# A change to a kernel

A Trainium2 kernel in raw Bass. Each change is traced through the code before it is run; then its result is given, and at the end why.

## The reference

~~~python
import numpy as np
import jax
import jax.numpy as jnp
def _softmax(x, axis=-1):
    return jax.nn.softmax(x, axis=axis)
def _gelu(x):
    return jax.nn.gelu(x, approximate=True)
def _silu(x):
    return jax.nn.silu(x)
def _sigmoid(x):
    return jax.nn.sigmoid(x)
def _layernorm(x, axis=-1, eps=1e-05):
    m = jnp.mean(x, axis=axis, keepdims=True)
    v = jnp.var(x, axis=axis, keepdims=True)
    return (x - m) / jnp.sqrt(v + eps)
def _scatter_add(tgt, idx, src, axis=0):
    return tgt.at[idx].add(src)
def _segment_sum(src, seg, n):
    return jax.ops.segment_sum(src, seg, n)
kernel_name = 'mk_adj_resnorm_d1_adj_r2_32e0d1'
def setup_inputs(seed: int=0):
    np.random.seed(seed)
    _w = jnp.asarray
    def _rec_inputs():
        import jax
        import jax.numpy as jnp
        _gk = jax.random.key(seed)
        x = -8.776e-05 + 1 * jax.random.normal(jax.random.fold_in(_gk, 1), (8192, 128), jnp.float32)
        _a = jax.random.bernoulli(jax.random.fold_in(_gk, 2), 0.000244141, (8192, 8192))
        _a = jnp.logical_or(_a, jnp.eye(8192, dtype=bool))
        _af = _a.astype(jnp.float32)
        _af = _af * jax.random.uniform(jax.random.fold_in(_gk, 3), (8192, 8192), jnp.float32, 0.05, 1)
        adj = _af
        return (x, adj)
    x, adj = _rec_inputs()
    def _L0_gnn_setup():
        import jax, jax.numpy as jnp
        import numpy as np
        N = 10000
        D = 128
        F = 128
        K = F // 8
        key = jax.random.key(seed)
        k1, k2, k3, k4, k5 = jax.random.split(key, 5)
        h = jax.random.normal(k1, (N, D), dtype=jnp.float32)
        adj = jax.random.uniform(k2, (N, N), dtype=jnp.float32)
        W1 = jax.random.normal(k3, (D, K), dtype=jnp.float32) * 0.05
        W2 = jax.random.normal(k4, (K, D, F), dtype=jnp.float32) * 0.05
        b = jax.random.normal(k5, (K, F), dtype=jnp.float32) * 0.05
        return {'h': h, 'adj': adj, 'W1': W1, 'W2': W2, 'b': b}
    _L0_gnn_all = _L0_gnn_setup()
    _L0_gnn_in = {k: v for k, v in _L0_gnn_all.items() if k in ('W1', 'W2', 'b')}
    del _L0_gnn_all
    return {'x': x, 'adj': adj, 'L0_gnn_W1': _L0_gnn_in['W1'], 'L0_gnn_W2': _L0_gnn_in['W2'], 'L0_gnn_b': _L0_gnn_in['b']}
def reference(x, adj, L0_gnn_W1, L0_gnn_W2, L0_gnn_b):
    import jax
    import jax.numpy as jnp
    def _L0_gnn_ref(h, adj, W1, W2, b):
        import jax, jax.numpy as jnp
        import numpy as np
        N = 10000
        D = 128
        F = 128
        K = F // 8
        node = h @ W1
        hw = jnp.einsum('nc,kcf->nkf', h, W2)
        x = jnp.einsum('nk,nkf->nf', node, hw)
        x = adj @ x
        x = x + node @ b
        return jax.nn.relu(x)
    x = _layernorm(x + _L0_gnn_ref(x, adj, L0_gnn_W1, L0_gnn_W2, L0_gnn_b), axis=-1)
    return x
_drawn_inputs = setup_inputs
def setup_inputs(seed=0):
    import zlib
    import numpy as np
    out = dict(_drawn_inputs(seed))
    spreads = {}
    factors = {}
    for name, (base, spread) in spreads.items():
        noise = np.random.default_rng([zlib.crc32(name.encode()), seed]).standard_normal(out[name].shape)
        drawn = base * np.exp(spread * noise) if base else spread * noise
        out[name] = jnp.asarray(drawn.astype(out[name].dtype))
    for name, factor in factors.items():
        out[name] = (out[name] * factor).astype(out[name].dtype)
    return out
~~~

## The kernel

This version passes the check below.

~~~python
from contextlib import ExitStack
import concourse.bass as bass
from concourse import mybir
F32 = mybir.dt.float32
F32R = mybir.dt.float32r
ALU = mybir.AluOpType
ACT = mybir.ActivationFunctionType
P = 128
SQ = 32
NG = P // SQ
ROWS = 512
RG = ROWS // SQ
QT = ROWS // P
COLS = 1024
GC = COLS // NG
TC = COLS // P
HT = TC // 2
SPLIT = 5
LOP = 4
NATIVE = TC - SPLIT
ARING = 4
TRING = 2
SRING = 8
EPS = 1e-05
def graph_norm_kernel(nc, x, adj, W1, W2, b, out):
    N, D = x.shape
    K, _, F = W2.shape
    CH = N // COLS
    NB = N // ROWS
    KB = 512 // F
    KG = K // KB
    ORDER = (0, 2, 1, 3)
    KA = K // 2
    KV = K - KA
    SUMS = 2
    FOLDS = 2
    assert D == P and F == P and N % COLS == 0 and NB % 2 == 0
    assert KG == len(ORDER) and KA == 8 and LOP == SPLIT - 1
    assert (SPLIT * CH) % SRING == 0 and CH % ARING == 0 and CH % TRING == 0
    adj_v = adj.rearrange("(n r i) (c g j) -> n c g i r j", r=RG, i=SQ, c=CH, g=NG)
    x_cols = x.rearrange("(c g t i) d -> c g i t d", g=NG, t=TC, i=SQ)
    x_rows = x.rearrange("(n q p) d -> n p q d", q=QT, p=P)
    out_rows = out.rearrange("(n q p) d -> n p q d", q=QT, p=P)
    node_dram = nc.dram_tensor("node_transposed", [K, N], F32).ap()
    node_store_v = node_dram.rearrange("k (c g h i) -> c h k g i", g=NG, h=2, i=HT * SQ)
    node_load_v = node_dram.rearrange("k (n i) -> n k i", i=ROWS)
    with ExitStack() as ctx:
        def sem(name):
            return ctx.enter_context(nc.semaphore(name))
        def sb(name, shape, dtype=F32, scope=ctx):
            return scope.enter_context(nc.sbuf_tensor(name, shape, dtype))
        a_ring = sb("a_ring", [P, ARING, RG, GC])
        mix_hi = sb("mix_hi", [P, CH, SPLIT, F], F32R)
        mix_lo = sb("mix_lo", [P, CH, SPLIT, F], F32R)
        mix_f32 = sb("mix_f32", [P, CH, NATIVE, F])
        b_sb = sb("b_sb", [K, F])
        ones = sb("ones", [P, P])
        ident = sb("ident", [P, P])
        eps_sb = sb("eps_sb", [P, 1])
        nodeT = sb("nodeT", [K, 2, NG, HT * SQ])
        node_blk = sb("node_blk", [K, 2, ROWS])
        x_blk = sb("x_blk", [P, 2, QT, D])
        relu_sb = sb("relu_sb", [P, ROWS])
        y_sb = sb("y_sb", [P, QT, F])
        o_sb = sb("o_sb", [P, QT, F])
        stats = sb("stats", [P, QT, 6])
        mv = sb("mv", [P, QT, 2])
        std = sb("std", [P, QT])
        rstd = sb("rstd", [P, QT])
        with ExitStack() as early:
            w2_hi = sb("w2_hi", [P, K, F], F32R, early)
            w2_lo = sb("w2_lo", [P, K, F], F32R, early)
            w1_sb = sb("w1_sb", [P, K], scope=early)
            xc = sb("xc", [P, 2, HT, D], scope=early)
            xT = sb("xT", [P, 2, HT, P], scope=early)
            xT_hi = sb("xT_hi", [P, 2, HT, P], F32R, early)
            xT_lo = sb("xT_lo", [P, 2, HT, P], F32R, early)
            node = sb("node", [P, 2, HT, K], scope=early)
            scaled = sb("scaled", [P, 2, KA, F], scope=early)
            w2_sb = scaled[:].rearrange("p s k f -> p (s k) f")
            folded_sum = sb("folded_sum", [P, 2, 2, F], scope=early)
            part = sb("part", [P, 2, 2, F], scope=early)
            mix_raw = sb("mix_raw", [P, SPLIT, F], scope=early)
        hi_ring = sb("hi_ring", [P, SRING, ROWS], F32R)
        lo_ring = sb("lo_ring", [P, SRING, ROWS], F32R)
        t_ring = [sb(f"t_ring{s}", [P, TC, ROWS]) for s in reversed(range(TRING))][::-1]
        bank = [ctx.enter_context(nc.psum_tensor(f"bank{i}", [P, 512], F32)) for i in range(7)]
        acc = bank[0:2]
        prod = bank[0:4]
        turned_x = bank[4]
        node_ps = bank[5]
        nodeT_ps = bank[6]
        turned_o = bank[6]
        w1_in = sem("w1_in")
        w2_in = sem("w2_in")
        ones_set = sem("ones_set")
        ident_set = sem("ident_set")
        w2_hi_done = sem("w2_hi_done")
        w2_lo_done = sem("w2_lo_done")
        x_in = [sem(f"x_in{h}") for h in range(2)]
        x_turned = sem("x_turned")
        xT_copied = sem("xT_copied")
        xT_hi_done = sem("xT_hi_done")
        xT_lo_done = sem("xT_lo_done")
        node_done = sem("node_done")
        nodeT_copied = sem("nodeT_copied")
        node_copied = sem("node_copied")
        node_stored = [sem(f"node_stored{h}") for h in range(2)]
        prod_done = sem("prod_done")
        scaled_done = sem("scaled_done")
        folded = sem("folded")
        added = sem("added")
        summed = sem("summed")
        mix_lo_done = sem("mix_lo_done")
        mix_hi_done = sem("mix_hi_done")
        a_in = [sem(f"a_in{s}") for s in range(ARING)]
        transposed = sem("transposed")
        hi_done = sem("hi_done")
        lo_pool = sem("lo_pool")
        lo_dve = sem("lo_dve")
        native_used = sem("native_used")
        split_used = sem("split_used")
        node_in = [sem(f"node_in{s}") for s in range(2)]
        xb_in = [sem(f"xb_in{s}") for s in range(2)]
        acc_done = sem("acc_done")
        relu_done = sem("relu_done")
        o_turned = sem("o_turned")
        y_done = sem("y_done")
        stats_done = sem("stats_done")
        mv_done = sem("mv_done")
        std_done = sem("std_done")
        rstd_done = sem("rstd_done")
        normed = sem("normed")
        out_stored = sem("out_stored")
        UPC = 2
        def load_adj(eng, blk, c, groups):
            s = c % ARING
            for g in groups:
                eng.dma_start(a_ring[SQ * g:SQ * (g + 1), s], adj_v[blk, c, g]).then_inc(a_in[s], 16)
        def load_x_chunk(eng, c):
            for h in range(2):
                for g in range(NG):
                    eng.dma_start(xc[SQ * g:SQ * (g + 1), h],
                                  x_cols[c, g, :, HT * h:HT * (h + 1), :]).then_inc(x_in[h], 16)
        def next_chunk(blk, c):
            return (blk, c + ARING) if c + ARING < CH else (blk + 1, c + ARING - CH)
        TILES = TC * CH
        block = ctx.enter_context(nc.Block())
        @block.sync
        def _(sp):
            load_x_chunk(sp, 0)
            sp.dma_start(w1_sb[:], W1).then_inc(w1_in, 16)
            sp.dma_start(w2_sb, W2.rearrange("k c f -> c k f")).then_inc(w2_in, 16)
            sp.dma_start(b_sb[:], b).then_inc(w2_in, 16)
            def store_node(c, h):
                sp.wait_ge(nodeT_copied, 2 * c + h + 1)
                sp.dma_start(node_store_v[c, h], nodeT[:, h]).then_inc(node_stored[h], 16)
            def turn_over(c):
                sp.wait_ge(x_turned, 2 * c)
                load_x_chunk(sp, c)
                for h in range(2):
                    store_node(c - 1, h)
            turn_over(1)
            for c in range(ARING):
                load_adj(sp, 0, c, (0, 1))
            with sp.Fori(2, CH) as c:
                turn_over(c)
            for h in range(2):
                store_node(CH - 1, h)
            for h in range(2):
                sp.wait_ge(node_stored[h], 16 * CH)
            def store_out(blk):
                sp.wait_ge(normed, blk + 1)
                sp.dma_start(out_rows[blk], o_sb[:]).then_inc(out_stored, 16)
            def step(blk, par, first, last):
                for c in range(CH):
                    if not (last and c + ARING >= CH):
                        sp.wait_ge(transposed, UPC * (CH * blk + c + 1))
                        load_adj(sp, *next_chunk(blk, c), (0, 1))
                    if c == 0:
                        if not first:
                            sp.wait_ge(acc_done, blk - 1)
                        sp.dma_start(node_blk[:, par], node_load_v[blk]).then_inc(node_in[par], 16)
                    if c == 3:
                        if not first:
                            sp.wait_ge(y_done, blk - 1)
                        sp.dma_start(x_blk[:, par], x_rows[blk]).then_inc(xb_in[par], 16)
                    if c == CH - 1 and not (first and par == 0):
                        store_out(blk - 1)
            for par in range(2):
                step(par, par, True, False)
            with sp.Fori(1, NB // 2 - 1) as pair:
                for par in range(2):
                    step(2 * pair + par, par, False, False)
            for par in range(2):
                step(NB - 2 + par, par, False, par == 1)
            store_out(NB - 1)
            sp.wait_ge(out_stored, 16 * NB)
        @block.gpsimd
        def _(pool):
            nc.gpsimd.memset(eps_sb[:], EPS)
            nc.gpsimd.memset(ones[:], 1.0).then_inc(ones_set, 1)
            pool.wait_ge(ones_set, 1)
            nc.gpsimd.affine_select(out=ident[:], in_=ones[:], compare_op=ALU.is_equal, fill=0.0, base=0,
                                    pattern=[[-1, P]], channel_multiplier=1).then_inc(ident_set, 1)
            def lo_of_x(c, h, first):
                u = 2 * c + h
                pool.wait_ge(xT_hi_done, u + 1)
                if not first:
                    pool.wait_ge(prod_done, KG * HT * (u - 1))
                nc.gpsimd.tensor_tensor(xT_lo[:, h], xT[:, h], xT_hi[:, h], ALU.subtract).then_inc(xT_lo_done, 1)
            def fold(c, t, first):
                tile = TC * c + t
                par = t % 2
                sc = scaled[:, par]
                pool.wait_ge(scaled_done, KA * (tile + 1))
                nc.gpsimd.tensor_tensor(sc[:, 0:4], sc[:, 0:4], sc[:, 4:8], ALU.add).then_inc(folded, 1)
                pool.wait_ge(folded, FOLDS * tile + 1)
                if not (first and t < 2):
                    pool.wait_ge(summed, SUMS * (tile - 1))
                nc.gpsimd.tensor_tensor(folded_sum[:, par], sc[:, 0:2], sc[:, 2:4], ALU.add).then_inc(folded, 1)
            def lo_of_mix(c, t0, t1):
                pool.wait_ge(mix_hi_done, c + 1)
                nc.gpsimd.tensor_tensor(mix_lo[:, c, t0:t1], mix_raw[:, t0:t1], mix_hi[:, c, t0:t1],
                                        ALU.subtract).then_inc(mix_lo_done, 1)
            def fold_chunk(c, first, last):
                for t in range(TC):
                    if t % HT == 1 and not (last and t > HT):
                        h = 1 - t // HT
                        lo_of_x(c + t // HT, h, first and h == 1)
                    fold(c, t, first)
                    if t == TC - 2:
                        lo_of_mix(c, 0, 2)
                lo_of_mix(c, 2, SPLIT)
            lo_of_x(0, 0, True)
            fold_chunk(0, True, False)
            with pool.Fori(1, CH - 1) as c:
                fold_chunk(c, False, False)
            fold_chunk(CH - 1, False, True)
            pool.wait_ge(summed, SUMS * TILES)
            pool.wait_ge(mix_lo_done, 2 * CH)
            def step(blk):
                for c in range(CH):
                    for t in range(LOP):
                        u = CH * blk + c
                        i = SPLIT * u + t
                        s = (SPLIT * c + t) % SRING
                        pool.wait_ge(hi_done, i + 1)
                        if not (isinstance(i, int) and i < SRING):
                            pool.wait_ge(split_used, i - SRING + 1)
                        nc.gpsimd.tensor_tensor(lo_ring[:, s], t_ring[c % TRING][:, t], hi_ring[:, s],
                                                ALU.subtract).then_inc(lo_pool, 1)
            step(0)
            with pool.Fori(1, NB) as blk:
                step(blk)
        @block.scalar
        def _(act):
            def copy_x(c, h, first):
                u = 2 * c + h
                act.wait_ge(x_turned, u + 1)
                if not first:
                    act.wait_ge(prod_done, KG * HT * (u - 1))
                    act.wait_ge(xT_lo_done, u - 1)
                nc.scalar.copy(xT[:, h].rearrange("p t n -> p (t n)"), turned_x[:]).then_inc(xT_copied, 1)
            def hi_of_x(c, h):
                act.wait_ge(xT_copied, 2 * c + h + 1)
                nc.scalar.copy(xT_hi[:, h], xT[:, h]).then_inc(xT_hi_done, 1)
            def copy_node(c, h, first):
                u = 2 * c + h
                act.wait_ge(node_done, u + 1)
                if not first:
                    act.wait_ge(scaled_done, KA * HT * (u - 1))
                    act.wait_ge(added, KV * HT * (u - 1))
                nc.scalar.copy(node[:, h].rearrange("p t k -> p (t k)"),
                               node_ps[:, 0:HT * K]).then_inc(node_copied, 1)
            def copy_nodeT(c, h, first):
                act.wait_ge(node_done, 2 * c + h + 1)
                if not first:
                    act.wait_ge(node_stored[h], 16 * c)
                nc.scalar.copy(nodeT[:, h].rearrange("k g (t i) -> k t g i", t=HT),
                               nodeT_ps[0:K, :].rearrange("k (t g i) -> k t g i", t=HT, g=NG)
                               ).then_inc(nodeT_copied, 1)
            def hi_of_mix(c):
                act.wait_ge(summed, SUMS * (TC * c + SPLIT))
                nc.scalar.copy(mix_hi[:, c], mix_raw[:]).then_inc(mix_hi_done, 1)
            def scale_bank(c, t, q, first):
                tile = TC * c + t
                h, par = t // HT, t % 2
                if t % HT == 0:
                    act.wait_ge(node_copied, 2 * c + h + 1)
                if first and t == 0:
                    act.wait_ge(w2_lo_done, KG)
                if not (first and t < 2):
                    act.wait_ge(folded, FOLDS * (tile - 1))
                act.wait_ge(prod_done, KG * tile + ORDER.index(q) + 1)
                for k in range(KB * q, KB * (q + 1)):
                    nc.scalar.activation(scaled[:, par, k], prod[q][:, F * (k % KB):F * (k % KB + 1)],
                                         ACT.Copy, scale=node[:, h, t % HT, k:k + 1]).then_inc(scaled_done, 1)
            def scale_chunk(c, first, last):
                for t in range(TC):
                    scale_bank(c, t, 0, first)
                    h = 1 - t // HT
                    nxt = (c + t // HT, h)
                    more = not (last and h == 0)
                    other = first and h == 1
                    if more and t % HT == 1:
                        hi_of_x(*nxt)
                    if more and t % HT == 2:
                        copy_node(*nxt, other)
                    if more and t % HT == 3:
                        copy_nodeT(*nxt, other)
                    scale_bank(c, t, 1, first)
                    if more and t % HT == 0:
                        copy_x(*nxt, other)
                    if t == SPLIT + 1:
                        hi_of_mix(c)
            copy_x(0, 0, True)
            hi_of_x(0, 0)
            act.wait_ge(w2_in, 32)
            for q in ORDER:
                nc.scalar.copy(w2_hi[:, KB * q:KB * (q + 1)], w2_sb[:, KB * q:KB * (q + 1)]).then_inc(w2_hi_done, 1)
            copy_node(0, 0, True)
            copy_nodeT(0, 0, True)
            scale_chunk(0, True, False)
            for c in range(ARING):
                load_adj(act, 0, c, (2, 3))
            with act.Fori(1, CH - 1) as c:
                scale_chunk(c, False, False)
            scale_chunk(CH - 1, False, True)
            act.wait_ge(summed, SUMS * TILES)
            act.wait_ge(mix_lo_done, 2 * CH)
            def relu(blk, par):
                act.wait_ge(acc_done, blk + 1)
                act.wait_ge(o_turned, blk)
                nc.scalar.activation(relu_sb[:], acc[par][:], ACT.Relu).then_inc(relu_done, 1)
            def deviation(blk):
                act.wait_ge(mv_done, QT * (blk + 1))
                act.wait_ge(rstd_done, blk)
                nc.scalar.activation(std[:], mv[:, :, 1], ACT.Sqrt, bias=eps_sb[:]).then_inc(std_done, 1)
            def step(blk, par, first, last):
                for c in range(CH):
                    u = CH * blk + c
                    act.wait_ge(transposed, UPC * (u + 1))
                    if not (last and c + ARING >= CH):
                        load_adj(act, *next_chunk(blk, c), (2, 3))
                    for t in range(SPLIT):
                        i = SPLIT * u + t
                        s = (SPLIT * c + t) % SRING
                        if not (isinstance(i, int) and i < SRING):
                            act.wait_ge(split_used, i - SRING + 1)
                        nc.scalar.copy(hi_ring[:, s], t_ring[c % TRING][:, t]).then_inc(hi_done, 1)
                    if c == 1 and not (first and par == 0):
                        relu(blk - 1, 1 - par)
                    if c == 4 and not (first and par == 0):
                        deviation(blk - 1)
            for par in range(2):
                step(par, par, True, False)
            with act.Fori(1, NB // 2 - 1) as pair:
                for par in range(2):
                    step(2 * pair + par, par, False, False)
            for par in range(2):
                step(NB - 2 + par, par, False, par == 1)
            relu(NB - 1, 1)
            deviation(NB - 1)
        @block.vector
        def _(dve):
            def transpose(u, c, h):
                if not (isinstance(u, int) and u < TRING):
                    if h == 1:
                        dve.wait_ge(hi_done, SPLIT * (u - TRING + 1))
                        dve.wait_ge(lo_pool, LOP * (u - TRING + 1))
                        dve.wait_ge(lo_dve, u - TRING + 1)
                    else:
                        dve.wait_ge(native_used, u - TRING + 1)
                tiles = slice(SPLIT, TC) if h == 0 else slice(0, SPLIT)
                src = a_ring[:, c % ARING].rearrange("p r (t i) -> p t r i", i=SQ)[:, tiles]
                nc.vector.transpose(t_ring[c % TRING][:, tiles].rearrange("p t (r i) -> p t r i", i=SQ), src
                                    ).then_inc(transposed, 1)
            def combine(c, t, first):
                tile = TC * c + t
                h, par = t // HT, t % 2
                if not (first and t < 2):
                    dve.wait_ge(summed, SUMS * (tile - 1))
                for n in range(KV):
                    k = KA + n
                    if k % KB == 0:
                        dve.wait_ge(prod_done, KG * tile + ORDER.index(k // KB) + 1)
                    if not (first and t == 0 and n < 2):
                        dve.wait_ge(added, KV * tile + n - 1)
                    src = prod[k // KB][:, F * (k % KB):F * (k % KB + 1)]
                    factor = node[:, h, t % HT, k:k + 1]
                    dst = part[:, par, n % 2]
                    if n < 2:
                        ins = nc.vector.tensor_scalar(dst, src, factor, None, ALU.mult)
                    else:
                        ins = nc.vector.scalar_tensor_tensor(out=dst, in0=src, scalar=factor, in1=dst,
                                                             op0=ALU.mult, op1=ALU.add)
                    ins.then_inc(added, 1)
                    if not (first and t == 0):
                        last_c, last_t = (c, t - 1) if t else (c - 1, TC - 1)
                        if n == KB - 1:
                            join(last_c, last_t)
                        if n == KB + 1:
                            complete(last_c, last_t)
            def join(c, t):
                tile = TC * c + t
                dve.wait_ge(added, KV * (tile + 1))
                dve.wait_ge(folded, FOLDS * (tile + 1))
                nc.vector.tensor_tensor(part[:, t % 2], part[:, t % 2], folded_sum[:, t % 2],
                                        ALU.add).then_inc(summed, 1)
            def complete(c, t):
                dve.wait_ge(summed, SUMS * (TC * c + t) + 1)
                dst = mix_raw[:, t] if t < SPLIT else mix_f32[:, c, t - SPLIT]
                nc.vector.tensor_tensor(dst, part[:, t % 2, 0], part[:, t % 2, 1], ALU.add).then_inc(summed, 1)
            def combine_chunk(c, first, last):
                for t in range(TC):
                    if t % HT == 0:
                        dve.wait_ge(node_copied, 2 * c + t // HT + 1)
                    if t == 1 and not first:
                        dve.wait_ge(mix_lo_done, 2 * c)
                    combine(c, t, first)
                    if last and t in (2, 5):
                        if t == 2:
                            dve.wait_ge(a_in[0], 16 * NG)
                        transpose(0, 0, t // 3)
            for n, q in enumerate(ORDER):
                dve.wait_ge(w2_hi_done, n + 1)
                w = slice(KB * q, KB * (q + 1))
                nc.vector.tensor_tensor(w2_lo[:, w], w2_sb[:, w], w2_hi[:, w], ALU.subtract).then_inc(w2_lo_done, 1)
            combine_chunk(0, True, False)
            with dve.Fori(1, CH - 1) as c:
                combine_chunk(c, False, False)
            combine_chunk(CH - 1, False, True)
            join(CH - 1, TC - 1)
            complete(CH - 1, TC - 1)
            dve.wait_ge(summed, SUMS * TILES)
            dve.wait_ge(mix_lo_done, 2 * CH)
            def lo_part(u, c):
                i = SPLIT * u + LOP
                s = (SPLIT * c + LOP) % SRING
                dve.wait_ge(hi_done, i + 1)
                if not (isinstance(i, int) and i < SRING):
                    dve.wait_ge(split_used, i - SRING + 1)
                nc.vector.tensor_tensor(lo_ring[:, s], t_ring[c % TRING][:, LOP], hi_ring[:, s],
                                        ALU.subtract).then_inc(lo_dve, 1)
            def finish(pair, par, stage):
                blk = 2 * pair + par
                if stage == 0:
                    dve.wait_ge(o_turned, blk + 1)
                    dve.wait_ge(xb_in[par], 16 * (pair + 1))
                    nc.vector.tensor_tensor(y_sb[:].rearrange("p q f -> p (q f)"), turned_o[:],
                                            x_blk[:, par].rearrange("p q f -> p (q f)"), ALU.add
                                            ).then_inc(y_done, 1)
                if stage == 1:
                    dve.wait_ge(y_done, blk + 1)
                    for q in range(QT):
                        nc.vector.bn_stats(stats[:, q], y_sb[:, q]).then_inc(stats_done, 1)
                if stage == 2:
                    for q in range(QT):
                        nc.vector.bn_aggr(mv[:, q], stats[:, q]).then_inc(mv_done, 1)
                if stage == 3:
                    dve.wait_ge(std_done, blk + 1)
                    nc.vector.reciprocal(rstd[:], std[:]).then_inc(rstd_done, 1)
                if stage == 4:
                    dve.wait_ge(rstd_done, blk + 1)
                    dve.wait_ge(out_stored, 16 * blk)
                    for q in range(QT):
                        ins = nc.vector.tensor_scalar(o_sb[:, q], y_sb[:, q], mv[:, q, 0:1],
                                                      rstd[:, q:q + 1], ALU.subtract, ALU.mult)
                    ins.then_inc(normed, 1)
            def before_variances(blk):
                dve.wait_ge(stats_done, QT * (blk + 1))
                dve.wait_ge(std_done, blk)
            STAGE_AT = {8: 0, 9: 1, 10: 2, 12: 3, 14: 4}
            def step(pair, par, first):
                blk = 2 * pair + par
                for c in range(CH):
                    u = CH * blk + c
                    early = first and c == 0
                    dve.wait_ge(a_in[c % ARING], 16 * NG * (CH // ARING * blk + c // ARING + 1))
                    for h in range(2):
                        stage = STAGE_AT.get(UPC * c + h)
                        if stage == 2 and not first:
                            before_variances(blk - 1)
                        if not early:
                            transpose(u, c, h)
                        if stage is not None and not first:
                            finish(pair - 1 + par, 1 - par, stage)
                    if not (first and c == 0):
                        lo_part(u - 1, (c - 1) % CH)
            for par in range(2):
                step(0, par, par == 0)
            with dve.Fori(1, NB // 2) as pair:
                for par in range(2):
                    step(pair, par, False)
            lo_part(NB * CH - 1, CH - 1)
            for stage in range(5):
                if stage == 2:
                    before_variances(NB - 1)
                finish(NB // 2 - 1, 1, stage)
        @block.tensor
        def _(pe):
            def turn_x(c, h):
                u = 2 * c + h
                pe.wait_ge(x_in[h], 16 * NG * (c + 1))
                pe.wait_ge(xT_copied, u)
                for t in range(HT):
                    ins = nc.tensor.transpose(turned_x[:, P * t:P * (t + 1)], xc[:, h, t], ident[:])
                ins.then_inc(x_turned, 1)
            def make_node(c, h):
                u = 2 * c + h
                pe.wait_ge(xT_copied, u + 1)
                pe.wait_ge(node_copied, u)
                pe.wait_ge(nodeT_copied, u)
                nc.tensor.matmul(nodeT_ps[0:K, :], w1_sb[:], xT[:, h].rearrange("p t n -> p (t n)"),
                                 start=True, stop=True)
                for t in range(HT):
                    ins = nc.tensor.matmul(node_ps[:, K * t:K * (t + 1)], xT[:, h, t], w1_sb[:],
                                           start=True, stop=True)
                ins.then_inc(node_done, 1)
            def products(c, t, first):
                h = t // HT
                if t % HT == 0:
                    pe.wait_ge(xT_hi_done, 2 * c + h + 1)
                    pe.wait_ge(xT_lo_done, 2 * c + h + 1)
                hi, lo = xT_hi[:, h, t % HT], xT_lo[:, h, t % HT]
                for n, q in enumerate(ORDER):
                    if first and t == 0:
                        pe.wait_ge(w2_lo_done, n + 1)
                    elif q < KG // 2:
                        pe.wait_ge(scaled_done, KA * (TC * c + t - 1) + KB * (q + 1))
                    else:
                        pe.wait_ge(added, KV * (TC * c + t - 1) + KB * (q - KG // 2 + 1))
                    w = slice(KB * q, KB * (q + 1))
                    w_hi = w2_hi[:, w].rearrange("p k f -> p (k f)")
                    w_lo = w2_lo[:, w].rearrange("p k f -> p (k f)")
                    nc.tensor.matmul(prod[q][:], lo, w_hi, start=True, stop=False)
                    nc.tensor.matmul(prod[q][:], hi, w_lo, start=False, stop=False)
                    nc.tensor.matmul(prod[q][:], hi, w_hi, start=False, stop=True).then_inc(prod_done, 1)
            def mix_chunk(c, first, last):
                for t in range(TC):
                    products(c, t, first)
                    h = 1 - t // HT
                    if not (last and h == 0):
                        if t % HT == 0:
                            turn_x(c + t // HT, h)
                        if t % HT == 1:
                            make_node(c + t // HT, h)
            pe.wait_ge(ident_set, 1)
            turn_x(0, 0)
            pe.wait_ge(w1_in, 16)
            make_node(0, 0)
            mix_chunk(0, True, False)
            with pe.Fori(1, CH - 1) as c:
                mix_chunk(c, False, False)
            mix_chunk(CH - 1, False, True)
            pe.wait_ge(summed, SUMS * TILES)
            pe.wait_ge(mix_lo_done, 2 * CH)
            def turn_result(blk):
                pe.wait_ge(relu_done, blk + 1)
                pe.wait_ge(y_done, blk)
                for q in range(QT):
                    ins = nc.tensor.transpose(turned_o[:, P * q:P * (q + 1)], relu_sb[:, P * q:P * (q + 1)],
                                              ident[:])
                ins.then_inc(o_turned, 1)
            def step(pair, par, first):
                blk = 2 * pair + par
                if not first:
                    pe.wait_ge(relu_done, blk - 1)
                sums = acc[par][:]
                for c in range(CH):
                    u = CH * blk + c
                    pe.wait_ge(transposed, UPC * u + 1)
                    for t in range(SPLIT, TC):
                        ins = nc.tensor.matmul(sums, mix_f32[:, c, t - SPLIT], t_ring[c % TRING][:, t],
                                               start=(c == 0 and t == SPLIT), stop=False)
                    ins.then_inc(native_used, 1)
                    for t in range(SPLIT):
                        s = (SPLIT * c + t) % SRING
                        pe.wait_ge(hi_done, SPLIT * u + t + 1)
                        if t < LOP:
                            pe.wait_ge(lo_pool, LOP * u + t + 1)
                        else:
                            pe.wait_ge(lo_dve, u + 1)
                        nc.tensor.matmul(sums, mix_lo[:, c, t], hi_ring[:, s], start=False, stop=False)
                        nc.tensor.matmul(sums, mix_hi[:, c, t], lo_ring[:, s], start=False, stop=False)
                        nc.tensor.matmul(sums, mix_hi[:, c, t], hi_ring[:, s], start=False, stop=False
                                         ).then_inc(split_used, 1)
                    if c == 1 and not (first and par == 0):
                        turn_result(blk - 1)
                pe.wait_ge(node_in[par], 16 * (pair + 1))
                nc.tensor.matmul(sums, b_sb[:], node_blk[:, par], start=False, stop=True
                                 ).then_inc(acc_done, 1)
            for par in range(2):
                step(0, par, True)
            with pe.Fori(1, NB // 2) as pair:
                for par in range(2):
                    step(pair, par, False)
            turn_result(NB - 1)
def kernel(x, adj, L0_gnn_W1, L0_gnn_W2, L0_gnn_b):
    import numpy as np
    import concourse.bacc as bacc
    from concourse.bass_utils import run_bass_kernel_spmd
    nc = bacc.Bacc("TRN2", target_bir_lowering=False, num_devices=1)
    arrays = {"x": x, "adj": adj, "W1": L0_gnn_W1, "W2": L0_gnn_W2, "b": L0_gnn_b}
    arrays = {name: np.ascontiguousarray(a) for name, a in arrays.items()}
    ins = [nc.dram_tensor(name, a.shape, mybir.dt.from_np(a.dtype), kind="ExternalInput").ap()
           for name, a in arrays.items()]
    out = nc.dram_tensor("out", x.shape, F32, kind="ExternalOutput").ap()
    graph_norm_kernel(nc, *ins, out)
    return run_bass_kernel_spmd(nc, [arrays], core_ids=[0]).results[0]["out"]
~~~

## The check

Each version is built for the chip and then run in the instruction-level simulator with its race detector on. The run must end, and the outputs must be finite and agree with the reference within bounds. A version can fail by a data race, a semaphore race, a deadlock, NaN or inf, wrong values, a read of memory that it has not written, or a refusal by the build. The simulator fills memory that was never written with NaN and refuses most reads of bytes that still belong to an earlier tile.

## Change 1, to the kernel above

~~~diff
--- before.py
+++ after.py
@@ -35,6 +35,8 @@
     SUMS = 2
     FOLDS = 2
     assert D == P and F == P and N % COLS == 0 and NB % 2 == 0
+    TERMS = 3
+    assert TERMS * K <= P and 2 * K == SQ and TC * K == P
     assert KG == len(ORDER) and KA == 8 and LOP == SPLIT - 1
     assert (SPLIT * CH) % SRING == 0 and CH % ARING == 0 and CH % TRING == 0
     adj_v = adj.rearrange("(n r i) (c g j) -> n c g i r j", r=RG, i=SQ, c=CH, g=NG)
@@ -42,7 +44,7 @@
     x_rows = x.rearrange("(n q p) d -> n p q d", q=QT, p=P)
     out_rows = out.rearrange("(n q p) d -> n p q d", q=QT, p=P)
     node_dram = nc.dram_tensor("node_transposed", [K, N], F32).ap()
-    node_store_v = node_dram.rearrange("k (c g h i) -> c h k g i", g=NG, h=2, i=HT * SQ)
+    node_store_v = node_dram.rearrange("k (c g t i) -> c t k g i", g=NG, t=TC, i=SQ)
     node_load_v = node_dram.rearrange("k (n i) -> n k i", i=ROWS)
     with ExitStack() as ctx:
         def sem(name):
@@ -53,12 +55,14 @@
         mix_hi = sb("mix_hi", [P, CH, SPLIT, F], F32R)
         mix_lo = sb("mix_lo", [P, CH, SPLIT, F], F32R)
         mix_f32 = sb("mix_f32", [P, CH, NATIVE, F])
-        b_sb = sb("b_sb", [K, F])
+        b_sb = sb("b_sb", [TERMS * K, F])
+        b_parts = sb("b_parts", [TERMS * K, F], F32R)
         ones = sb("ones", [P, P])
         ident = sb("ident", [P, P])
         eps_sb = sb("eps_sb", [P, 1])
-        nodeT = sb("nodeT", [K, 2, NG, HT * SQ])
-        node_blk = sb("node_blk", [K, 2, ROWS])
+        nodeT = sb("nodeT", [TC * K, P])
+        node_blk = sb("node_blk", [TERMS * K, ROWS])
+        node_parts = sb("node_parts", [TERMS * K, ROWS], F32R)
         x_blk = sb("x_blk", [P, 2, QT, D])
         relu_sb = sb("relu_sb", [P, ROWS])
         y_sb = sb("y_sb", [P, QT, F])
@@ -93,6 +97,9 @@
         turned_o = bank[6]
         w1_in = sem("w1_in")
         w2_in = sem("w2_in")
+        b_in = sem("b_in")
+        b_hi_done = sem("b_hi_done")
+        b_lo_done = sem("b_lo_done")
         ones_set = sem("ones_set")
         ident_set = sem("ident_set")
         w2_hi_done = sem("w2_hi_done")
@@ -103,9 +110,10 @@
         xT_hi_done = sem("xT_hi_done")
         xT_lo_done = sem("xT_lo_done")
         node_done = sem("node_done")
+        node_turned = sem("node_turned")
         nodeT_copied = sem("nodeT_copied")
         node_copied = sem("node_copied")
-        node_stored = [sem(f"node_stored{h}") for h in range(2)]
+        node_stored = sem("node_stored")
         prod_done = sem("prod_done")
         scaled_done = sem("scaled_done")
         folded = sem("folded")
@@ -120,7 +128,9 @@
         lo_dve = sem("lo_dve")
         native_used = sem("native_used")
         split_used = sem("split_used")
-        node_in = [sem(f"node_in{s}") for s in range(2)]
+        node_in = sem("node_in")
+        node_hi_done = sem("node_hi_done")
+        node_lo_done = sem("node_lo_done")
         xb_in = [sem(f"xb_in{s}") for s in range(2)]
         acc_done = sem("acc_done")
         relu_done = sem("relu_done")
@@ -132,6 +142,8 @@
         rstd_done = sem("rstd_done")
         normed = sem("normed")
         out_stored = sem("out_stored")
+        TURN_AT = 3
+        NODE_AT = 3
         UPC = 2
         def load_adj(eng, blk, c, groups):
             s = c % ARING
@@ -151,24 +163,24 @@
             load_x_chunk(sp, 0)
             sp.dma_start(w1_sb[:], W1).then_inc(w1_in, 16)
             sp.dma_start(w2_sb, W2.rearrange("k c f -> c k f")).then_inc(w2_in, 16)
-            sp.dma_start(b_sb[:], b).then_inc(w2_in, 16)
-            def store_node(c, h):
-                sp.wait_ge(nodeT_copied, 2 * c + h + 1)
-                sp.dma_start(node_store_v[c, h], nodeT[:, h]).then_inc(node_stored[h], 16)
+            for term in range(TERMS):
+                sp.dma_start(b_sb[K * term:K * (term + 1)], b).then_inc(b_in, 16)
+            def store_node(c):
+                sp.wait_ge(nodeT_copied, c + 1)
+                for t in range(TC):
+                    sp.dma_start(node_store_v[c, t], nodeT[K * t:K * (t + 1)].rearrange(
+                        "k (g i) -> k g i", g=NG)).then_inc(node_stored, 16)
             def turn_over(c):
                 sp.wait_ge(x_turned, 2 * c)
                 load_x_chunk(sp, c)
-                for h in range(2):
-                    store_node(c - 1, h)
+                store_node(c - 1)
             turn_over(1)
             for c in range(ARING):
                 load_adj(sp, 0, c, (0, 1))
             with sp.Fori(2, CH) as c:
                 turn_over(c)
-            for h in range(2):
-                store_node(CH - 1, h)
-            for h in range(2):
-                sp.wait_ge(node_stored[h], 16 * CH)
+            store_node(CH - 1)
+            sp.wait_ge(node_stored, 16 * TC * CH)
             def store_out(blk):
                 sp.wait_ge(normed, blk + 1)
                 sp.dma_start(out_rows[blk], o_sb[:]).then_inc(out_stored, 16)
@@ -178,9 +190,9 @@
                         sp.wait_ge(transposed, UPC * (CH * blk + c + 1))
                         load_adj(sp, *next_chunk(blk, c), (0, 1))
                     if c == 0:
-                        if not first:
-                            sp.wait_ge(acc_done, blk - 1)
-                        sp.dma_start(node_blk[:, par], node_load_v[blk]).then_inc(node_in[par], 16)
+                        sp.wait_ge(node_lo_done, blk)
+                        for term in range(TERMS):
+                            sp.dma_start(node_blk[K * term:K * (term + 1)], node_load_v[blk]).then_inc(node_in, 16)
                     if c == 3:
                         if not first:
                             sp.wait_ge(y_done, blk - 1)
@@ -250,6 +262,10 @@
                             pool.wait_ge(split_used, i - SRING + 1)
                         nc.gpsimd.tensor_tensor(lo_ring[:, s], t_ring[c % TRING][:, t], hi_ring[:, s],
                                                 ALU.subtract).then_inc(lo_pool, 1)
+                    if c == NODE_AT:
+                        pool.wait_ge(node_hi_done, blk + 1)
+                        nc.gpsimd.tensor_tensor(node_parts[0:K], node_blk[0:K], node_parts[0:K],
+                                                ALU.subtract).then_inc(node_lo_done, 1)
             step(0)
             with pool.Fori(1, NB) as blk:
                 step(blk)
@@ -269,17 +285,16 @@
                 u = 2 * c + h
                 act.wait_ge(node_done, u + 1)
                 if not first:
+                    if h == 0:
+                        act.wait_ge(node_turned, c)
                     act.wait_ge(scaled_done, KA * HT * (u - 1))
                     act.wait_ge(added, KV * HT * (u - 1))
                 nc.scalar.copy(node[:, h].rearrange("p t k -> p (t k)"),
                                node_ps[:, 0:HT * K]).then_inc(node_copied, 1)
-            def copy_nodeT(c, h, first):
-                act.wait_ge(node_done, 2 * c + h + 1)
-                if not first:
-                    act.wait_ge(node_stored[h], 16 * c)
-                nc.scalar.copy(nodeT[:, h].rearrange("k g (t i) -> k t g i", t=HT),
-                               nodeT_ps[0:K, :].rearrange("k (t g i) -> k t g i", t=HT, g=NG)
-                               ).then_inc(nodeT_copied, 1)
+            def copy_nodeT(c):
+                act.wait_ge(node_turned, c + 1)
+                act.wait_ge(node_stored, 16 * TC * c)
+                nc.scalar.copy(nodeT[:], nodeT_ps[:, 0:P]).then_inc(nodeT_copied, 1)
             def hi_of_mix(c):
                 act.wait_ge(summed, SUMS * (TC * c + SPLIT))
                 nc.scalar.copy(mix_hi[:, c], mix_raw[:]).then_inc(mix_hi_done, 1)
@@ -307,8 +322,8 @@
                         hi_of_x(*nxt)
                     if more and t % HT == 2:
                         copy_node(*nxt, other)
-                    if more and t % HT == 3:
-                        copy_nodeT(*nxt, other)
+                    if t == TURN_AT + 1:
+                        copy_nodeT(c)
                     scale_bank(c, t, 1, first)
                     if more and t % HT == 0:
                         copy_x(*nxt, other)
@@ -316,11 +331,12 @@
                         hi_of_mix(c)
             copy_x(0, 0, True)
             hi_of_x(0, 0)
-            act.wait_ge(w2_in, 32)
+            act.wait_ge(w2_in, 16)
             for q in ORDER:
                 nc.scalar.copy(w2_hi[:, KB * q:KB * (q + 1)], w2_sb[:, KB * q:KB * (q + 1)]).then_inc(w2_hi_done, 1)
             copy_node(0, 0, True)
-            copy_nodeT(0, 0, True)
+            act.wait_ge(b_in, 16 * TERMS)
+            nc.scalar.copy(b_parts[:], b_sb[:]).then_inc(b_hi_done, 1)
             scale_chunk(0, True, False)
             for c in range(ARING):
                 load_adj(act, 0, c, (2, 3))
@@ -351,6 +367,10 @@
                         nc.scalar.copy(hi_ring[:, s], t_ring[c % TRING][:, t]).then_inc(hi_done, 1)
                     if c == 1 and not (first and par == 0):
                         relu(blk - 1, 1 - par)
+                    if c == NODE_AT:
+                        act.wait_ge(node_in, 16 * TERMS * (blk + 1))
+                        act.wait_ge(acc_done, blk)
+                        nc.scalar.copy(node_parts[:], node_blk[:]).then_inc(node_hi_done, 1)
                     if c == 4 and not (first and par == 0):
                         deviation(blk - 1)
             for par in range(2):
@@ -427,6 +447,9 @@
                 dve.wait_ge(w2_hi_done, n + 1)
                 w = slice(KB * q, KB * (q + 1))
                 nc.vector.tensor_tensor(w2_lo[:, w], w2_sb[:, w], w2_hi[:, w], ALU.subtract).then_inc(w2_lo_done, 1)
+            dve.wait_ge(b_hi_done, 1)
+            rest = slice(K * (TERMS - 1), K * TERMS)
+            nc.vector.tensor_tensor(b_parts[rest], b_sb[rest], b_parts[rest], ALU.subtract).then_inc(b_lo_done, 1)
             combine_chunk(0, True, False)
             with dve.Fori(1, CH - 1) as c:
                 combine_chunk(c, False, False)
@@ -511,13 +534,15 @@
                 u = 2 * c + h
                 pe.wait_ge(xT_copied, u + 1)
                 pe.wait_ge(node_copied, u)
-                pe.wait_ge(nodeT_copied, u)
-                nc.tensor.matmul(nodeT_ps[0:K, :], w1_sb[:], xT[:, h].rearrange("p t n -> p (t n)"),
-                                 start=True, stop=True)
                 for t in range(HT):
                     ins = nc.tensor.matmul(node_ps[:, K * t:K * (t + 1)], xT[:, h, t], w1_sb[:],
                                            start=True, stop=True)
                 ins.then_inc(node_done, 1)
+            def turn_node(c):
+                pe.wait_ge(node_copied, 2 * c + 2)
+                pe.wait_ge(nodeT_copied, c)
+                nc.tensor.transpose(nodeT_ps[:, 0:P], node[:].rearrange("p h t k -> p (h t k)"), ident[:]
+                                    ).then_inc(node_turned, 1)
             def products(c, t, first):
                 h = t // HT
                 if t % HT == 0:
@@ -546,6 +571,8 @@
                             turn_x(c + t // HT, h)
                         if t % HT == 1:
                             make_node(c + t // HT, h)
+                    if t == TURN_AT:
+                        turn_node(c)
             pe.wait_ge(ident_set, 1)
             turn_x(0, 0)
             pe.wait_ge(w1_in, 16)
@@ -554,6 +581,7 @@
             with pe.Fori(1, CH - 1) as c:
                 mix_chunk(c, False, False)
             mix_chunk(CH - 1, False, True)
+            pe.wait_ge(b_lo_done, 1)
             pe.wait_ge(summed, SUMS * TILES)
             pe.wait_ge(mix_lo_done, 2 * CH)
             def turn_result(blk):
@@ -588,9 +616,8 @@
                                          ).then_inc(split_used, 1)
                     if c == 1 and not (first and par == 0):
                         turn_result(blk - 1)
-                pe.wait_ge(node_in[par], 16 * (pair + 1))
-                nc.tensor.matmul(sums, b_sb[:], node_blk[:, par], start=False, stop=True
-                                 ).then_inc(acc_done, 1)
+                pe.wait_ge(node_lo_done, blk + 1)
+                nc.tensor.matmul(sums, b_parts[:], node_parts[:], start=False, stop=True).then_inc(acc_done, 1)
             for par in range(2):
                 step(0, par, True)
             with pe.Fori(1, NB // 2) as pair:
~~~

### Trace

1. The hunks, in order.
 - Constants: `TERMS = 3` and an assert: 48 <= 128, 2*16 = 32, 8*16 = 128. All hold for K = 16.
 - `node_store_v` is split by (c, t) instead of (c, h).
 - SBUF: `b_sb` [48,128], new `b_parts` F32R [48,128], `nodeT` [128,128], `node_blk` [48,512], new `node_parts` F32R [48,512].
 - Semaphores: new `b_in`, `b_hi_done`, `b_lo_done`, `node_turned`, `node_hi_done`, `node_lo_done`; `node_stored` and `node_in` become single.
 - SP: three loads of `b`, eight node stores per chunk, three node loads per block.
 - Pool: one subtract per block at c = 3.
 - ACT: changed `copy_node` and `copy_nodeT`, a copy into `b_parts`, a copy into `node_parts` at c = 3.
 - DVE: one subtract on `b_parts[32:48]`.
 - PE: the `nodeT_ps` matmul goes, `turn_node` comes in bank 6, and the bias matmul uses 48 rows.

2. Layout of the node matrix. `node[:].rearrange("p h t k -> p (h t k)")` is [128, 2*4*16 = 128]. Its transpose has partition 16*(4h+t)+k and column p. Since `x_cols` places row (c g t i) at partition 32g+i and tile t, `nodeT[16t:16t+16]` holds k by (g i). The store target `node_store_v[c, t]` is [16, 4, 32] with strides N, 256, 1, so row = 1024c + 256g + 32t + i. That is the order of `x_cols`. `node_load_v` reads plain rows. The layout agrees.

3. Does `turn_node` read complete data? It waits `node_copied >= 2c+2`. `copy_node(c,1)` runs on ACT at t = 2 of chunk c and gives count 2c+2, and (c,0) came before. PE reaches `turn_node(c)` after products of t = 3, which already need `scaled_done` of tile t = 2. No cycle: `copy_node(c,1)` needs `node_done` 2c+2, from `make_node(c,1)` at PE's t = 1. In the last chunk `more` is true for h = 1, so the copy exists there too.

4. Is `node` overwritten while the transpose reads it? `copy_node(c+1,0)` runs at t = 6 of chunk c and waits `node_turned >= c+1`, which is `turn_node(c)` done. `copy_node(c+1,1)` has no such wait, but follows on ACT the wait for h = 0. For c = 0 both copies carry first = True and nothing has read yet. Closed.

5. Bank 6. `turn_node(c)` waits `nodeT_copied >= c`, so ACT's copy of c-1 has finished. `copy_nodeT(c)` waits `node_turned >= c+1` and sits at t = 4, after `scale_bank(c,4,0)`; that needs products of t = 4, issued after `turn_node(c)`. No cycle. The removed `nodeT_copied` wait in `make_node` went with the removed matmul; `node_ps` keeps its `node_copied` wait. A later `turn_result(0)` also writes bank 6. Was the last copy waited for? `relu_done` follows `acc_done`, which follows `node_lo_done`, `node_hi_done`, `node_in`, and SP's load issued after all stores, each after `nodeT_copied`. Ordered through semaphores.

6. `nodeT` and `node_stored`. ACT's copy for c waits `node_stored >= 128c`. Eight DMAs of one chunk share the semaphore, which the Trainium skill's DMA page warns about: with two transfers in flight an intermediate count does not show which bytes landed. Here stores of c are issued only after `nodeT_copied >= c+1`, that is after the wait, so 128c can only be the complete sum. c = 0: 0; c = 1: 128, `store_node(0)` in `turn_over(1)`; c = 7: 896. SP's end wait is 1024 = 16*8*8, all stores.

7. Can SP block PE? `turn_over(c)` loads x first, then waits `nodeT_copied >= c`. PE needs x of chunk 2 at chunk 1, t = 4. SP must have passed `store_node(0)` (ACT, chunk 0, t = 4) and see `x_turned >= 4` (`turn_x(1,1)` at chunk 1, t = 0). Both come earlier. No cycle.

8. Bias parts. ACT waits `b_in >= 48`, all three loads, and writes `b_parts[0:48]`. DVE waits `b_hi_done` and replaces rows 32..47 by `b - hi`, both SBUF inputs starting at partition 32, one quadrant. PE waits `b_lo_done`, which carries ACT's write with it. `w2_in` falls from 32 to 16 because `b` no longer counts there. ACT's wait depends on SP only, so startup cannot lock.

9. Node parts. ACT copies 48 rows after `node_in >= 48(blk+1)`; Pool after `node_hi_done` replaces rows 0..15 by node - hi. The matmul over 48 rows gives lo*b_hi + hi*b_hi + hi*b_lo, a split product missing only lo*lo. Both operands are F32R and written by engines as F32R; lhsT [48,128] and rhs [48,512] fill one bank. ACT and Pool start at partition 0. Pool touches SBUF only. In-place `in1 = out` has the same element pattern.

10. Is the now single `node_blk` safe? SP waits `node_lo_done >= blk` before reloading: blk 0 waits 0, blk 1 waits 1, blk 15 waits 15. `node_lo_done` follows `node_hi_done`, so both readers of the previous block are through. `node_in` cannot run ahead, since the next three loads come after this chain.

11. Is the single `node_parts` safe? ACT waits `acc_done >= blk`, so the matmul of blk-1 has finished, and with it Pool's write. Can this wait lock? ACT already met `acc_done >= blk` in `relu(blk-1)` at c = 1. For blk = 0 the wait is 0.

12. Does the new `node_in` wait on ACT lock? SP issues the loads at c = 0 of blk, after `transposed` for chunk 0 of blk and `store_out(blk-2)` at the end of blk-1. That store needs DVE stages in blk-1, which need ACT's `deviation(blk-2)` at c = 4 of blk-1, already past. Chunk 0 needs adj loads ACT issued at c = 4 of blk-1. Pool's wait at c = 3 follows its four subtracts; ACT's five copies of c = 3 need `split_used` up to 12 at most in block 0, inside chunk 2, whose Pool parts are done. No cycle.

13. Space and overlays. Per partition: `nodeT` 4096 to 512, `node_blk` 4096 to 2048, `node_parts` +2048, `b_parts` +512: net -3072 bytes. The early region shifts as a whole; offsets inside it against the rings do not change. `node` lies at 32832 of it, under `t_ring[1]` (32768 to 49152). Is `turn_node(7)` read before DVE's first write there? ACT waits `node_turned >= 8` and then scales later tiles; DVE waits `summed` = 128, which needs those through Pool's `folded`. Ordered.

14. Weighing. No fault was found. The riskiest new access is ACT's rewrite of the single `node_parts` while PE may still read the previous block; `act.wait_ge(acc_done, blk)` closes it, and the shared `node_in` count is held by `sp.wait_ge(node_lo_done, blk)`. What remains is a builder rule on the 48-row F32R matmul, for which the Trainium skill does not say anything against. The forecast is a pass.

Verdict before the run: it passes the check (chance of passing: 88 in 100).

### Result

The version passed the check.

## Why change 1 passed

A near version failed with a data race:

~~~text
RaceCondition: Serialization hazard (Pool instruction with Q7 core 2 reading SBUF partitions 32-47 then Pool instruction with Q7 core 0 reading SBUF partitions 32-47): the earlier instruction is Pool instruction #9 and engine Pool is only synchronized with Pool instructions through #8 when the current instruction issues; two Q7 cores both reading, or both writing, the same 16 SBUF partitions at the same time can corrupt data and hang the Pool engine (seen on trn2 hardware). Make the Pool engine wait for the earlier instruction's completion before it issues the current one.
Earlier instruction:
[cut]
~~~

From that version to this one (the hunks that bear on the fault; 12 others are left out):

~~~diff
--- before.py
+++ after.py
@@ -248,7 +246,4 @@
                 lo_of_mix(c, 2, SPLIT)
             lo_of_x(0, 0, True)
-            pool.wait_ge(b_hi_done, 1)
-            rest = slice(K * (TERMS - 1), K * TERMS)
-            nc.gpsimd.tensor_tensor(b_parts[rest], b_sb[rest], b_parts[rest], ALU.subtract).then_inc(b_lo_done, 1)
             fold_chunk(0, True, False)
             with pool.Fori(1, CH - 1) as c:
@@ -453,4 +448,7 @@
                 w = slice(KB * q, KB * (q + 1))
                 nc.vector.tensor_tensor(w2_lo[:, w], w2_sb[:, w], w2_hi[:, w], ALU.subtract).then_inc(w2_lo_done, 1)
+            dve.wait_ge(b_hi_done, 1)
+            rest = slice(K * (TERMS - 1), K * TERMS)
+            nc.vector.tensor_tensor(b_parts[rest], b_sb[rest], b_parts[rest], ALU.subtract).then_inc(b_lo_done, 1)
             combine_chunk(0, True, False)
             with dve.Fori(1, CH - 1) as c:
~~~

The easiest place to break is the `b` residual, which must subtract rows 32 to 47: `rest = slice(K * (TERMS - 1), K * TERMS)` with K = 16. In the near version Pool did it, right after `lo_of_x(0, 0, True)`, behind only `pool.wait_ge(b_hi_done, 1)`. That semaphore reports ACT's copy and says nothing about Pool's earlier subtract.

The message supplies the rule: two Q7 cores must not both read, or both write, the same 16 partitions at once. Cores count from the operand's start partition. The earlier subtract starts at 0, so core 2 serves 32-47; the residual starts at 32, so core 0 does. Pool instruction #9 is likely the `lo_of_x` subtract, since the message's detail is cut. The Trainium skill's GPSIMD page likewise says consecutive Pool instructions are no barrier between cores.

This version puts the subtract on DVE after `dve.wait_ge(b_hi_done, 1)`; PE still waits for `b_lo_done`. Pool's remaining new subtract, `node_parts[0:K]`, starts at partition 0 like its neighbours, so core 0 keeps partitions 0-15. Putting the node residual in the first group and the `b` residual in the last makes that possible. The single `node_parts` is held by `act.wait_ge(acc_done, blk)`.

The trace in hindsight. The forecast was right. Step 8 reached the deciding place, DVE's subtract on rows 32 to 47, but tested only its waits and the quadrant of its inputs. Step 9 noted that "ACT and Pool start at partition 0", the fact that saves the node subtract, without tying it to the Q7 cores and their neighbours. Step 14 named `node_parts` reuse as the riskiest access; that is sound, but it is not where the near version broke. The result settles for the simulator step 14's open doubt, the 48-row F32R matmul, which built and gave values within bounds; a chip run is not run.

To carry over. When a Pool instruction is added on a slice that does not start at partition 0, map its Q7 cores from that start and check that a wait covers the preceding Pool instruction where another core serves the same 16 partitions.
